# A change to a kernel

A Trainium2 kernel in Tile for eight cores. Each change is traced through the code before it is run; then its result is given, and at the end why.

## The inputs

From the reference program:

~~~python
kernel_name = 'mk_flamingo_gated_d1_seqx_r8_1ed11f'
~~~

The reference program's inputs, by name, type and shape, before any split over the cores:

~~~text
x: bfloat16 [32, 128, 128]
ctx_1024: bfloat16 [32, 128, 128]
g_xattn: bfloat16 [1]
g_ffn: bfloat16 [1]
L0_xattn_Wq: bfloat16 [1024, 128]
L0_xattn_Wk: bfloat16 [1024, 128]
L0_xattn_Wv: bfloat16 [1024, 128]
L0_xattn_Wo: bfloat16 [128, 1024]
L0_xattn_bo: bfloat16 [128]
L0_ffn_router_w: bfloat16 [8, 128]
L0_ffn_w_gate: bfloat16 [8, 128, 256]
L0_ffn_w_up: bfloat16 [8, 128, 256]
L0_ffn_w_down: bfloat16 [8, 256, 128]
~~~

## The kernel

This version passes the check below.

~~~python
import concourse.bass as bass
import concourse.tile as tile
from concourse import mybir
from concourse.kernels.custom_comms.mesh import tile_mesh_allgather_device
F32 = mybir.dt.float32
BF16 = mybir.dt.bfloat16
U32 = mybir.dt.uint32
I32 = mybir.dt.int32
ALU = mybir.AluOpType
AF = mybir.ActivationFunctionType
NB, S, D, H, DH, E, HID = 4, 128, 128, 16, 64, 8, 256
BUFS = {"S": 2, "p": 3, "ot": 2, "y": 1}
def input_shard_spec():
    rows = (("core_a", "core_b", "hbm"), None, None)
    return {"x": rows, "ctx_1024": rows}
def kernel(tc, ins, outs):
    nc = tc.nc
    with tc.sbuf_pool(name="const", bufs=1) as cp:
        body(tc, nc, ins, outs, cp)
class Plan:
    AFTER = {"PE": 190, "ACT": 170, "DVE": 100, "POOL": 110, "DMA": 0}
    def __init__(self, bufs):
        self.ops, self.bufs = {}, bufs
    WEIGHT, WINDOW, COLD = 120, 5.0, 5000
    def add(self, name, eng, cost, fn=None, deps=(), tag=None, uses=(), after=(), rank=-9.0):
        self.ops[name] = dict(eng=eng, cost=cost, fn=fn, deps=list(deps) + list(uses), tag=tag, uses=list(uses),
                              after=list(after), rank=rank)
    def lag(self, a, b):
        if a["eng"] == b["eng"]:
            return {"PE": 0, "ACT": 60, "DVE": 130, "POOL": 60, "DMA": 0}[a["eng"]]
        return self.AFTER[a["eng"]]
    def run(self):
        ops = self.ops
        users = {n: [] for n in ops}
        for n, o in ops.items():
            for d in set(o["uses"]):
                users[d].append(n)
        end, start, order = {}, {}, []
        free = {"PE": 0, "ACT": 0, "DVE": 0, "POOL": 0}
        allocs = {t: [] for t in self.bufs}
        todo = list(ops)
        for n in todo:
            if ops[n]["eng"] == "DMA":
                start[n], end[n] = 0, ops[n]["cost"]
        todo = [n for n in todo if n not in end]
        def ready(n):
            o = ops[n]
            t = 0
            for d in o["deps"]:
                if d not in end:
                    return None
                t = max(t, end[d] + self.lag(ops[d], o))
            for d in o["after"]:
                if d not in end:
                    return None
                t = max(t, end[d] if ops[d]["eng"] == o["eng"] else 0)
            if o["tag"]:
                held = allocs[o["tag"]]
                if len(held) >= self.bufs[o["tag"]]:
                    old = held[len(held) - self.bufs[o["tag"]]]
                    for x in users[old]:
                        if x not in end:
                            return None
                        t = max(t, end[x] + (0 if ops[x]["eng"] == o["eng"] else self.AFTER[ops[x]["eng"]]))
            return t
        while todo:
            best = None
            front = min(ops[n]["rank"] for n in todo) + self.WINDOW
            for n in todo:
                if ops[n]["rank"] > front:
                    continue
                t = ready(n)
                if t is None:
                    continue
                t = max(t, free[ops[n]["eng"]])
                key = (t + self.WEIGHT * ops[n]["rank"], t)
                if best is None or key < best[0]:
                    best = (key, n)
            (_, t), n = best
            o = ops[n]
            start[n], end[n] = t, t + o["cost"] * (1.6 if o["eng"] == "PE" and t < self.COLD else 1)
            free[o["eng"]] = end[n]
            if o["tag"]:
                allocs[o["tag"]].append(n)
            todo.remove(n)
            order.append(n)
        return order, start, end
def body(tc, nc, ins, outs, cp):
    PE, ACT, DVE = mybir.EngineType.PE, mybir.EngineType.Activation, mybir.EngineType.DVE
    pool, work = [None], [None]
    def ps(tag, dt=F32):
        return pool[0].tile([128, 512 if dt == F32 else 1024], dt, name=tag, tag=tag, bufs=BUFS[tag])
    def evac(eng, dst, src):
        if eng == "ACT":
            nc.scalar.copy(dst, src)
        else:
            nc.vector.tensor_copy(dst, src)
    def cost(eng, cols, bf16=False):
        if eng == "ACT":
            return 50 + cols * 0.84
        return 65 + cols * (0.52 if bf16 else 1.045)
    x_sb = cp.tile([128, 2, 2, D], BF16, name="x_sb")
    c_sb = cp.tile([128, 2, 2, D], BF16, name="c_sb")
    w_in = {n: cp.tile([128, 4, 2, D], BF16, name=f"w{n}_sb") for n in ("q", "k", "v")}
    wo_sb = cp.tile([128, 1024], BF16, name="wo_sb")
    bo_sb = cp.tile([1, D], BF16, name="bo_sb")
    g_sb = cp.tile([128, 2], BF16, name="g_sb")
    rw_sb = cp.tile([E, D], BF16, name="rw_sb")
    wg_sb = cp.tile([128, E, HID], BF16, name="wg_sb")
    wu_sb = cp.tile([128, E, HID], BF16, name="wu_sb")
    wd_sb = cp.tile([128, E, 2, D], BF16, name="wd_sb")
    def rows512(ap):
        names = "abc"[: len(ap.shape)]
        flat = ap.rearrange(f"{' '.join(names)} -> ({' '.join(names)})")
        return flat.rearrange("(i p f) -> p i f", p=128, f=256)
    def load(dst, ap, eng=None):
        (eng or nc.sync).dma_start(out=dst[:].rearrange("p i t d -> p i (t d)"), in_=rows512(ap))
    def load_half(n, h):
        ap = rows512(ins["L0_xattn_W" + n][:, :])
        nc.sync.dma_start(out=w_in[n][:, 2 * h:2 * h + 2].rearrange("p i t d -> p i (t d)"), in_=ap[:, 2 * h:2 * h + 2])
    load(x_sb, ins["x"][:, :, :])
    load(c_sb, ins["ctx_1024"][:, :, :], nc.scalar)
    for h in range(2):
        for n in ("k", "q", "v"):
            load_half(n, h)
    nc.sync.dma_start(out=wo_sb[:], in_=ins["L0_xattn_Wo"][:, :])
    nc.sync.dma_start(out=wg_sb[:], in_=ins["L0_ffn_w_gate"][:, :, :].rearrange("e d h -> d e h"))
    nc.sync.dma_start(out=wu_sb[:], in_=ins["L0_ffn_w_up"][:, :, :].rearrange("e d h -> d e h"))
    load(wd_sb, ins["L0_ffn_w_down"][:, :, :])
    warm = cp.tile([128, 512], BF16, name="warm")
    nc.vector.memset(warm[:], 0.0)
    dummy = cp.tile([128, 1], F32, name="dummy")
    nc.vector.memset(dummy[:], 0.0)
    nc.scalar.activation(dummy[:], dummy[:], AF.Exp)
    ident = cp.tile([128, 128], BF16, name="ident")
    ones_bf = cp.tile([128, 128], BF16, name="ones_bf")
    mhalf = cp.tile([128, NB], F32, name="mhalf")
    v_sb = cp.tile([128, NB, H, DH + 1], BF16, name="v_sb")
    iota8 = cp.tile([128, E], F32, name="iota8")
    cT = cp.tile([128, 2, 2, 128], BF16, name="cT")
    xnT = cp.tile([128, 2, 2, 128], BF16, name="xnT")
    wT = {n: cp.tile([128, 1024], BF16, name=f"w{n}T") for n in ("q", "k", "v")}
    woT = cp.tile([128, 8, D], BF16, name="woT")
    mv1 = cp.tile([128, 4, 2], F32, name="mv1")
    rs1 = cp.tile([128, 4], F32, name="rs1")
    xn = cp.tile([128, 2, 2, D], BF16, name="xn")
    qkT = cp.tile([128, 8, 2, 512], BF16, name="qkT")
    rl_all = cp.tile([128, 2, 8, 4], F32, name="rl_all")
    oT = [cp.tile([128, 8, 2, 2, 64], BF16, name=f"oT{i}") for i in range(2)]
    tg = cp.tile([128, 2], F32, name="tg")
    bo_g = cp.tile([1, D], BF16, name="bo_g")
    wo_p = cp.tile([128, H, 2, 32], BF16, name="wo_p")
    rwT = cp.tile([128, E], BF16, name="rwT")
    x2 = [cp.tile([128, 2, D], F32, name=f"x2_{i}") for i in range(2)]
    hiT = [cp.tile([128, 2, 128], BF16, name=f"hiT{i}") for i in range(2)]
    xg = [cp.tile([128, E, 256], BF16, name=f"xg{i}") for i in range(2)]
    mine = [cp.tile([128, 256], BF16, name=f"mine{i}") for i in range(2)]
    every = [cp.tile([128, 8, 256], BF16, name=f"every{i}") for i in range(2)]
    plan = Plan(BUFS)
    add = plan.add
    T, Q = {}, {}
    for n, t in dict(x=2450, c=3000, k0=3300, q0=3700, v0=4100, k1=4500, q1=4900, v1=5300, wo=6100, wg=7700, wu=9300,
                     wd=10900, gx=5600, bo=9500, rw=10000, gf=10500).items():
        add(n, "DMA", t)
    def make_ident():
        nc.gpsimd.memset(ones_bf[:], 1.0)
        nc.gpsimd.affine_select(out=ident[:], in_=ones_bf[:], pattern=[[-1, 128]], compare_op=ALU.is_equal,
                                fill=0.0, base=0, channel_multiplier=1)
        nc.gpsimd.memset(mhalf[:], -0.5)
        nc.gpsimd.dma_start(out=g_sb[:, 0:1], in_=ins["g_xattn"][:].unsqueeze(0).broadcast_to([128, 1]))
    def warm_up(n):
        p = ps("y")
        for _ in range(n):
            nc.tensor.matmul(p[:], lhsT=warm[:, 0:128], rhs=warm[:], start=True, stop=True)
    def more_constants():
        nc.gpsimd.memset(v_sb[:, :, :, DH:DH + 1], 1.0)
        nc.gpsimd.iota(iota8[:], pattern=[[1, E]], base=0, channel_multiplier=0, allow_small_or_imprecise_dtypes=True)
        nc.gpsimd.dma_start(out=bo_sb[:], in_=ins["L0_xattn_bo"][:].unsqueeze(0))
        nc.gpsimd.dma_start(out=rw_sb[:], in_=ins["L0_ffn_router_w"][:, :])
        nc.gpsimd.dma_start(out=g_sb[:, 1:2], in_=ins["g_ffn"][:].unsqueeze(0).broadcast_to([128, 1]))
    def permute_wo():
        nc.gpsimd.tensor_copy(wo_p[:], wo_sb[:].rearrange("p (h w t) -> p h t w", h=H, t=2))
    add("ident", "POOL", 2200, make_ident)
    add("warm", "PE", 2900, lambda: warm_up(6), tag="y")
    add("warm2", "PE", 850, lambda: warm_up(2), tag="y", after=["wqT0_t"], rank=-5.5)
    add("const", "POOL", 1900, more_constants, after=["pow1"], rank=-2.5)
    add("wo_p", "POOL", 976, permute_wo, ["wo"], after=["pow1"], rank=-2.5)
    def stats(src, mv, k):
        st = work[0].tile([128, 6], F32, name="bst", bufs=16)
        T["st", k] = st
        nc.vector.bn_stats(out=st[:], in_=src)
    def rstd(mv, out, n):
        ve = work[0].tile([128, n], F32, name="ve", bufs=8)
        nc.vector.tensor_scalar_add(ve[:], mv, 1e-5)
        return ve
    def norm_ops(key, deps, src, mv, rs, apply, rank):
        for t in range(2):
            add(("bn", key, t), "DVE", 202, lambda t=t: stats(src(t), mv, (key, t)), deps, rank=rank)
            add(("ag", key, t), "DVE", 75,
                lambda t=t: nc.vector.bn_aggr(out=mv[:, t, :], in_=T["st", (key, t)][:]), [("bn", key, t)], rank=rank)
        def ve():
            T["ve", key] = v = work[0].tile([128, 2], F32, name="ve", bufs=4)
            nc.vector.tensor_scalar_add(v[:], mv[:, :, 1], 1e-5)
        add(("ve", key), "DVE", 70, ve, [("ag", key, 0), ("ag", key, 1)], rank=rank)
        add(("pow%d" % key) if key < 2 else ("pow", key), "POOL", 664,
            lambda: nc.gpsimd.tensor_tensor(out=rs[:], in0=T["ve", key][:], in1=mhalf[:, 0:2], op=ALU.pow), [("ve", key), "ident"], rank=rank)
        for t in range(2):
            add(("xf", key, t), "DVE", 240, lambda t=t: nc.vector.tensor_scalar(
                out=apply(t), in0=src(t), scalar1=mv[:, t, 0:1], scalar2=rs[:, t:t + 1],
                op0=ALU.subtract, op1=ALU.mult), [("pow%d" % key) if key < 2 else ("pow", key)], rank=rank)
    for i in range(2):
        mv = cp.tile([128, 2, 2], F32, name=f"mva{i}")
        rs = cp.tile([128, 2], F32, name=f"rsa{i}")
        norm_ops(i, ["x"], lambda t, i=i: x_sb[:, i, t, :], mv, rs, lambda t, i=i: xn[:, i, t, :], -7.0 if i == 0 else -3.0)
    def tokens(name, dst, src, pairs, deps, eng, rank):
        n = len(pairs)
        def go():
            T[name] = p = ps("p", BF16)
            pv = p[:, 0:n * 256].rearrange("p (i b t w) -> p i t b w", i=n, b=2, t=2)
            for k, i in enumerate(pairs):
                for t in range(2):
                    nc.tensor.transpose(pv[:, k, t], src[:, i, t, :], ident[:])
        add(name + "_t", "PE", 160 * n, go, deps + ["ident"], tag="p", rank=rank)
        add(name, eng, cost(eng, 256 * n, True), lambda: evac(
            eng, dst[:, pairs[0]:pairs[-1] + 1].rearrange("p i b c -> p (i b c)"), T[name][:, 0:n * 256]),
            uses=[name + "_t"], rank=rank)
    def weight(n, h, eng, rank):
        name = f"w{n}T{h}"
        def go():
            T[name] = p = ps("p", BF16)
            pv = p[:, 0:512].rearrange("p (c h t w) -> p c t h w", c=2, h=4, t=2)
            for c in range(2):
                for t in range(2):
                    nc.tensor.transpose(pv[:, c, t], w_in[n][:, 2 * h + c, t, :], ident[:])
        add(name + "_t", "PE", 320, go, [f"{n}{h}", "ident"], tag="p", rank=rank)
        add(name, eng, cost(eng, 512, True), lambda: evac(eng, wT[n][:, h * 512:(h + 1) * 512], T[name][:, 0:512]),
            uses=[name + "_t"], rank=rank)
    tokens("cT", cT, c_sb, (0, 1), ["c"], "ACT", -6.0)
    weight("k", 0, "ACT", -5.5)
    weight("q", 0, "DVE", -4.5)
    tokens("xnT0", xnT, xn, (0,), [("xf", 0, 0), ("xf", 0, 1)], "DVE", -5.0)
    weight("v", 0, "DVE", -1.5)
    weight("k", 1, "DVE", -0.5)
    weight("q", 1, "DVE", -0.5)
    weight("v", 1, "DVE", 2.0)
    tokens("xnT1", xnT, xn, (1,), [("xf", 1, 0), ("xf", 1, 1)], "DVE", 3.0)
    def proj_qk(u):
        i, c = divmod(u, 8)
        T["q", u] = p = ps("p")
        nc.tensor.matmul(p[:, 0:256], lhsT=wT["q"][:, c * 128:(c + 1) * 128],
                         rhs=xnT[:, i].rearrange("p b c -> p (b c)"), start=True, stop=True)
        nc.tensor.matmul(p[:, 256:512], lhsT=wT["k"][:, c * 128:(c + 1) * 128],
                         rhs=cT[:, i].rearrange("p b c -> p (b c)"), start=True, stop=True)
    def proj_v(u):
        i, c = divmod(u, 8)
        T["v", u] = p = ps("p")
        for b in range(2):
            nc.tensor.matmul(p[:, b * 128:(b + 1) * 128], lhsT=cT[:, i, b, :],
                             rhs=wT["v"][:, c * 128:(c + 1) * 128], start=True, stop=True)
    def scores(u):
        j = u % 2
        rows = slice(j * 64, j * 64 + 64)
        T["s", u] = s_ps = ps("S")
        for k in range(2):
            i, c = divmod(u - j + k, 8)
            for bb in range(2):
                n = k * 2 + bb
                nc.tensor.matmul(s_ps[:, n * 128:(n + 1) * 128],
                                 lhsT=qkT[rows, c, i, 256 + bb * 128:384 + bb * 128],
                                 rhs=qkT[rows, c, i, bb * 128:bb * 128 + 128], start=True, stop=True)
    def soft(u):
        T["a", u] = work[0].tile([128, 512], BF16, name="a_t", bufs=16)
        nc.scalar.activation(T["a", u][:], T["s", u][:], AF.Exp, scale=0.125)
    def probs(u, j, bb):
        n = (u % 2) * 2 + bb
        return T["a", u - u % 2 + j][:, n * 128:(n + 1) * 128]
    def values(u, probs=probs):
        i, c = divmod(u, 8)
        T["o", u] = o_ps = ps("ot")
        for bb in range(2):
            for j in range(2):
                k = bb * 2 + j
                nc.tensor.matmul(o_ps[:, k * 65:(k + 1) * 65], lhsT=probs(u, j, bb),
                                 rhs=v_sb[:, 2 * i + bb, 2 * c + j, :], start=True, stop=True)
    def recip(u):
        i, c = divmod(u, 8)
        nc.vector.reciprocal(rl_all[:, i, c, :], T["o", u][:, 0:260].rearrange("p (k d) -> p k d", d=65)[:, :, 64])
    def divide(u):
        i, c = divmod(u, 8)
        ov = T["o", u][:, 0:260].rearrange("p (k d) -> p k d", d=65)
        T["on", u] = work[0].tile([128, 4, DH], BF16, name="o_n", bufs=16)
        nc.vector.tensor_tensor(out=T["on", u][:], in0=ov[:, :, 0:64],
                                in1=rl_all[:, i, c, :].unsqueeze(2).broadcast_to([128, 4, 64]), op=ALU.mult)
    def turn(u):
        T["t", u] = p = ps("p", BF16)
        for bb in range(2):
            nc.tensor.transpose(p[:, bb * 128:(bb + 1) * 128],
                                T["on", u][:, 2 * bb:2 * bb + 2, :].rearrange("p j d -> p (j d)"), ident[:])
    def keep(u, eng):
        i, c = divmod(u, 8)
        evac(eng, oT[i][:, c].rearrange("p t b w -> p b t w"),
             T["t", u][:, 0:256].rearrange("p (b t w) -> p b t w", b=2, t=2))
    def gather(u):
        i, c = divmod(u, 8)
        if u == 0:
            T["y"] = ps("y")
        for t in range(2):
            out = T["y"][:, i * 256 + t * 128:i * 256 + (t + 1) * 128]
            nc.tensor.matmul(out, lhsT=oT[i][:, c, t].rearrange("p b w -> p (b w)"), rhs=woT[:, c, :],
                             start=(c == 0 and t == 0), stop=False, skip_group_check=True)
            if c == 7:
                nc.tensor.matmul(out, lhsT=ones_bf[0:1, 0:128], rhs=bo_g[:], start=False, stop=True,
                                 skip_group_check=True)
    for u in range(16):
        i, c = divmod(u, 8)
        h = c // 4
        ev = "DVE" if u == 1 else "ACT"
        veng = "ACT" if u % 2 == 1 else "DVE"
        teng = "DVE"
        prev = (lambda n: [(n, u - 1)] if u else [])
        add(("qk", u), "PE", 280, lambda u=u: proj_qk(u), [f"wqT{h}", f"wkT{h}", f"xnT{i}", "cT"], tag="p",
            after=prev("qk"), rank=u - 3.5)
        add(("qke", u), ev, cost(ev, 512), lambda u=u, ev=ev: evac(ev, qkT[:, u % 8, u // 8], T["q", u][:]),
            uses=[("qk", u)], rank=u - 3.4)
        add(("v", u), "PE", 140, lambda u=u: proj_v(u), [f"wvT{h}", "cT"], tag="p", after=prev("v"), rank=u - 0.3)
        add(("ve", u, 0), veng, cost(veng, 256), lambda u=u, i=i, c=c, e=veng: evac(
            e, v_sb[:, 2 * i:2 * i + 2, 2 * c:2 * c + 2, 0:DH],
            T["v", u][:, 0:256].rearrange("p (b j d) -> p b j d", b=2, j=2)), uses=[("v", u)], rank=u - 0.2)
        add(("s", u), "PE", 290, lambda u=u: scores(u), [("qke", u - u % 2), ("qke", u - u % 2 + 1)], tag="S",
            after=prev("s"), rank=u - 1)
        add(("e", u), "ACT", 478, lambda u=u: soft(u), uses=[("s", u)], after=prev("e"), rank=u)
        add(("av", u), "PE", 140, lambda u=u: values(u),
            [("e", u - u % 2), ("e", u - u % 2 + 1), ("ve", u, 0), "const"], tag="ot", after=prev("av"), rank=u + 1.2 - u % 2 * 0.5)
        add(("r", u), "DVE", 90, lambda u=u: recip(u), uses=[("av", u)], rank=u + 1.3)
        add(("m", u), "DVE", 335, lambda u=u: divide(u), [("r", u)], uses=[("av", u)], rank=u + 1.3)
        add(("t", u), "PE", 140, lambda u=u: turn(u), [("m", u)], tag="p", rank=u + 1.8)
        add(("te", u), teng, cost(teng, 256, True), lambda u=u, e=teng: keep(u, e), uses=[("t", u)], rank=u + 1.9)
        add(("y", u), "PE", 140, lambda u=u: gather(u), [("te", u), "woT"], tag="y" if u == 0 else None,
            after=prev("y"), uses=[("y", 0)] if u else [], rank=u + 2.4)
    ok = cp.tile([128, 64], F32, name="ok")
    ok_bf = cp.tile([128, 2], BF16, name="ok_bf")
    ok_all = cp.tile([128, 8, 2], BF16, name="ok_all")
    ok_min = cp.tile([128, 1], BF16, name="ok_min")
    bad = cp.tile([1, 1], I32, name="bad")
    rl_flat = rl_all[:].rearrange("p i c k -> p (i c k)")
    def in_range():
        nc.gpsimd.tensor_scalar(out=ok[:], in0=rl_flat, scalar1=1e-30, scalar2=None, op0=ALU.is_ge)
    def both():
        nc.vector.scalar_tensor_tensor(out=ok[:], in0=rl_flat, scalar=1e20, in1=ok[:], op0=ALU.is_le, op1=ALU.mult)
    def least():
        nc.vector.tensor_reduce(out=ok_bf[:, 0:1], in_=ok[:], axis=mybir.AxisListType.X, op=ALU.min)
    def tell():
        nc.gpsimd.tensor_copy(ok_bf[:, 1:2], ok_bf[:, 0:1])
        tile_mesh_allgather_device(tc, ok_all[:], ok_bf[:], "R p c -> S p R c", replica_groups=[list(range(8))])
    def least_all():
        nc.vector.tensor_reduce(out=ok_min[:], in_=ok_all[:, :, 0], axis=mybir.AxisListType.X, op=ALU.min)
    def count():
        T["okn"] = p = ps("p")
        nc.tensor.matmul(p[0:1, 0:1], lhsT=ok_min[:], rhs=ones_bf[:, 0:1], start=True, stop=True)
    def judge():
        nc.vector.tensor_scalar(out=bad[:], in0=T["okn"][0:1, 0:1], scalar1=127.5, scalar2=None, op0=ALU.is_lt)
    add("ok0", "POOL", 150, in_range, [("r", u) for u in range(16)], rank=18.0)
    add("ok1", "DVE", 130, both, ["ok0"], rank=18.2)
    add("ok2", "DVE", 130, least, ["ok1"], rank=18.2)
    add("tell", "POOL", 1500, tell, ["ok2"], rank=19.0)
    add("ok3", "DVE", 90, least_all, ["tell"], after=[("h", 1, 6)], rank=35.0)
    add("okn", "PE", 40, count, ["ok3"], tag="p", after=[("u", 1, 7)], rank=35.0)
    add("bad", "DVE", 70, judge, uses=["okn"], rank=35.0)
    def wo_turn():
        T["wo"] = p = ps("p", BF16)
        for c in range(8):
            nc.tensor.transpose(p[:, c * 128:(c + 1) * 128],
                                wo_p[:, c * 2:(c + 1) * 2].rearrange("p h t w -> p (h t w)"), ident[:])
    add("tg0", "ACT", 95, lambda: nc.scalar.activation(tg[:, 0:1], g_sb[:, 0:1], AF.Tanh), ["gx"], after=["const"], rank=-1.0)
    add("tg1", "ACT", 95, lambda: nc.scalar.activation(tg[:, 1:2], g_sb[:, 1:2], AF.Tanh), ["gf"], after=["const"], rank=-1.0)
    add("bo_g", "DVE", 163, lambda: nc.vector.tensor_scalar_mul(bo_g[:], bo_sb[:], tg[0:1, 0:1]), ["tg0", "bo"], rank=0.5)
    add("wo_t", "PE", 600, wo_turn, ["wo_p", "ident"], tag="p", rank=0.5)
    add("woT", "DVE", 658, lambda: nc.vector.tensor_scalar_mul(
        woT[:].rearrange("p c d -> p (c d)"), T["wo"][:], tg[:, 0:1]), ["tg0", "bo_g"], uses=["wo_t"], rank=0.5)
    def rw_turn():
        T["rw"] = p = ps("p", BF16)
        nc.tensor.transpose(p[:, 0:E], rw_sb[:], ident[0:E, 0:E])
    add("rw_t", "PE", 30, rw_turn, ["rw"], tag="p", after=[("v", 6)], rank=4.0)
    add("rwT", "DVE", 69, lambda: nc.vector.tensor_copy(rwT[:], T["rw"][:, 0:E]), uses=["rw_t"], rank=4.0)
    def send(i, mine):
        tile_mesh_allgather_device(tc, every[i][:], mine[:], "R p c -> S p R c", replica_groups=[list(range(8))])
        dst = outs[0][:, :, :].rearrange("b s d -> (b s d)").rearrange("(r i p f) -> i p r f", r=8, i=2, p=128)
        nc.sync.dma_start(out=dst[i], in_=every[i][:])
    add("silu_table", "ACT", 1380, lambda: nc.scalar.activation(dummy[:], dummy[:], AF.Silu),
        after=[("e", u) for u in range(16)] + ["tg0", "tg1"], rank=15.5)
    def ffn(i):
        r0 = 8.0 + 8.0 * i
        m0 = 16.0 + 10.0 * i
        w = lambda n: (n, i)
        small = lambda name, shape, dt=F32: T.setdefault((name, i), cp.tile(shape, dt, name=f"{name}{i}"))
        mv, rs = small("mv2", [128, 2, 2]), small("rs2", [128, 2])
        xf, hi, lo = small("xf", [128, 2, D]), small("hi", [128, 2, D], BF16), small("lo", [128, 2, D], BF16)
        loT = small("loT", [128, 2, 128], BF16)
        mx, mi, mf = small("mx", [128, 2, 8]), small("mi", [128, 2, 8], U32), small("mf", [128, 2, 2])
        sg, den, gk = small("sg", [128, 2, 2]), small("den", [128, 2]), small("gk", [128, 2, 2])
        oh, ge = small("oh", [128, 2, 2, E]), small("ge", [128, 2, E], BF16)
        flat = hiT[i][:].rearrange("p t c -> p (t c)")
        add(w("res"), "DVE", 335, lambda: nc.vector.tensor_tensor(
            out=x2[i][:].rearrange("p t d -> p (t d)"), in0=T["y"][:, i * 256:(i + 1) * 256],
            in1=x_sb[:, i].rearrange("p t d -> p (t d)"), op=ALU.add), [("y", 8 * i + 7)], uses=[("y", 0)], rank=r0)
        norm_ops(2 + i, [w("res")], lambda t: x2[i][:, t, :], mv, rs, lambda t: xf[:, t, :], r0)
        add(w("hi"), "DVE", 202, lambda: nc.vector.tensor_copy(hi[:], xf[:]), [("xf", 2 + i, 0), ("xf", 2 + i, 1)], rank=r0)
        add(w("lo"), "DVE", 335, lambda: nc.vector.tensor_tensor(out=lo[:], in0=xf[:], in1=hi[:], op=ALU.subtract),
            [w("hi")], rank=r0)
        def flip(n, src):
            T[n, i] = p = ps("p", BF16)
            for t in range(2):
                nc.tensor.transpose(p[:, t * 128:(t + 1) * 128], src[:, t, :], ident[:])
        add(w("hi_t"), "PE", 140, lambda: flip("hp", hi), [w("hi")], tag="p", rank=r0)
        add(w("hiT"), "DVE", 198, lambda: nc.vector.tensor_copy(flat, T["hp", i][:, 0:256]), uses=[w("hi_t")], rank=r0)
        add(w("lo_t"), "PE", 140, lambda: flip("lp", lo), [w("lo")], tag="p", rank=r0)
        add(w("loT"), "DVE", 198, lambda: nc.vector.tensor_copy(loT[:].rearrange("p t c -> p (t c)"),
                                                                T["lp", i][:, 0:256]), uses=[w("lo_t")], rank=r0)
        def logits():
            T["lg", i] = lp = ps("p")
            for t in range(2):
                nc.tensor.matmul(lp[:, t * E:(t + 1) * E], lhsT=hiT[i][:, t, :], rhs=rwT[:], start=True, stop=False)
                nc.tensor.matmul(lp[:, t * E:(t + 1) * E], lhsT=loT[:, t, :], rhs=rwT[:], start=False, stop=True)
        add(w("lg"), "PE", 100, logits, [w("hiT"), w("loT"), "rwT"], tag="p", rank=r0)
        for t in range(2):
            add(("mx", i, t), "DVE", 73, lambda t=t: nc.vector.max(out=mx[:, t, :], in_=T["lg", i][:, t * E:(t + 1) * E]),
                uses=[w("lg")], rank=r0)
        for t in range(2):
            add(("mi", i, t), "DVE", 77, lambda t=t: nc.vector.max_index(
                out=mi[:, t, :], in_max=mx[:, t, :], in_values=T["lg", i][:, t * E:(t + 1) * E]), [("mx", i, t)],
                uses=[w("lg")], rank=r0)
        add(w("th"), "ACT", 97, lambda: nc.scalar.activation(sg[:], mx[:, :, 0:2], AF.Tanh, scale=0.5),
            [("mx", i, 0), ("mx", i, 1)], rank=r0)
        add(w("mf"), "DVE", 71, lambda: nc.vector.tensor_copy(mf[:], mi[:, :, 0:2]), [("mi", i, 0), ("mi", i, 1)], rank=r0)
        add(w("oh"), "DVE", 102, lambda: nc.vector.tensor_tensor(
            out=oh[:], in0=iota8[:].unsqueeze(1).unsqueeze(1).broadcast_to([128, 2, 2, E]),
            in1=mf[:].unsqueeze(3).broadcast_to([128, 2, 2, E]), op=ALU.is_equal), [w("mf"), "const"], rank=r0)
        add(w("sg"), "DVE", 71, lambda: nc.vector.tensor_scalar(
            out=sg[:], in0=sg[:], scalar1=0.5, scalar2=0.5, op0=ALU.mult, op1=ALU.add), [w("th")], rank=r0)
        add(w("den"), "DVE", 71, lambda: nc.vector.scalar_tensor_tensor(
            out=den[:], in0=sg[:, :, 0], scalar=1e-10, in1=sg[:, :, 1], op0=ALU.add, op1=ALU.add), [w("sg")], rank=r0)
        add(w("rec"), "DVE", 81, lambda: nc.vector.reciprocal(den[:], den[:]), [w("den")], rank=r0)
        add(w("gk"), "DVE", 133, lambda: nc.vector.scalar_tensor_tensor(
            out=gk[:], in0=sg[:], scalar=tg[:, 1:2], in1=den[:].unsqueeze(2).broadcast_to([128, 2, 2]),
            op0=ALU.mult, op1=ALU.mult), [w("rec"), "tg1"], rank=r0)
        add(w("og"), "DVE", 102, lambda: nc.vector.tensor_tensor(
            out=oh[:], in0=oh[:], in1=gk[:].unsqueeze(3).broadcast_to([128, 2, 2, E]), op=ALU.mult), [w("gk"), w("oh")], rank=r0)
        add(w("ge"), "DVE", 85, lambda: nc.vector.tensor_tensor(
            out=ge[:], in0=oh[:, :, 0, :], in1=oh[:, :, 1, :], op=ALU.add), [w("og")], rank=r0)
        def spread(k):
            T["gb", i, k] = gb = ps("p")
            for e in range(2):
                for t in range(2):
                    nc.tensor.matmul(gb[:, e * 256 + t * 128:e * 256 + (t + 1) * 128],
                                     lhsT=ge[:, t, 2 * k + e:2 * k + e + 1].broadcast_to([128, 128]), rhs=ident[:],
                                     start=True, stop=True)
        def spread_copy(k):
            T["gbs", i, k] = gbs = work[0].tile([128, 2, 256], BF16, name="gbs", bufs=8)
            nc.scalar.copy(gbs[:].rearrange("p e c -> p (e c)"), T["gb", i, k][:])
        def scale(k):
            nc.gpsimd.tensor_tensor(out=xg[i][:, 2 * k:2 * k + 2, :], in0=flat.unsqueeze(1).broadcast_to([128, 2, 256]),
                                    in1=T["gbs", i, k][:], op=ALU.mult)
        for k in range(E // 2):
            add(("gb", i, k), "PE", 280, lambda k=k: spread(k), [w("ge")], tag="p", rank=m0 + 2 * k - 1)
            add(("gc", i, k), "ACT", 478, lambda k=k: spread_copy(k), uses=[("gb", i, k)], rank=m0 + 2 * k - 1)
            add(("xg", i, k), "POOL", 1107, lambda k=k: scale(k), [("gc", i, k), w("hiT")], rank=m0 + 2 * k - 1)
        def gate(e):
            T["gp", i, e] = p = ps("S")
            for c in range(2):
                nc.tensor.matmul(p[:, c * 256:(c + 1) * 256], lhsT=wg_sb[:, e, c::2], rhs=flat, start=True, stop=True)
        def silu(e):
            T["sl", i, e] = sl = work[0].tile([128, 512], BF16, name="sl", bufs=16)
            nc.scalar.activation(sl[:], T["gp", i, e][:], AF.Silu)
        def up(e):
            T["up", i, e] = p = ps("p")
            for c in range(2):
                nc.tensor.matmul(p[:, c * 256:(c + 1) * 256], lhsT=wu_sb[:, e, c::2], rhs=xg[i][:, e, :],
                                 start=True, stop=True)
        def mult(e):
            T["ht", i, e] = ht = work[0].tile([128, 2, 2, 128], BF16, name="ht", bufs=16)
            nc.vector.tensor_tensor(out=ht[:].rearrange("p c t w -> p (c t w)"), in0=T["sl", i, e][:],
                                    in1=T["up", i, e][:], op=ALU.mult)
        def down(e):
            if e == 0:
                T["acc", i] = ps("ot")
            for c in range(2):
                for t in range(2):
                    nc.tensor.matmul(T["acc", i][:, t * 128:(t + 1) * 128], lhsT=T["ht", i, e][:, c, t, :],
                                     rhs=wd_sb[:, e, c, :], start=(e == 0 and c == 0 and t == 0),
                                     stop=(e == E - 1 and c == 1 and t == 1), skip_group_check=True)
        def finish():
            nc.vector.tensor_tensor(out=mine[i][:], in0=T["acc", i][:, 0:256], in1=x2[i][:].rearrange("p t d -> p (t d)"),
                                    op=ALU.add)
            send(i, mine[i])
        for e in range(E):
            prev = lambda n: [(n, i, e - 1)] if e else []
            add(("g", i, e), "PE", 270, lambda e=e: gate(e), [w("hiT"), "wg"], tag="S", after=prev("g") or [("s", 15)], rank=m0 + e)
            add(("si", i, e), "ACT", 478, lambda e=e: silu(e), ["silu_table"], uses=[("g", i, e)], rank=m0 + e)
            add(("u", i, e), "PE", 270, lambda e=e: up(e), [("xg", i, e // 2), "wu"], tag="p", after=prev("u"), rank=m0 + e + 1)
            add(("h", i, e), "DVE", 602, lambda e=e: mult(e), [("si", i, e)], uses=[("u", i, e)], rank=m0 + e + 1)
            add(("d", i, e), "PE", 270, lambda e=e: down(e), [("h", i, e), "wd"], tag="ot" if e == 0 else None,
                uses=[("d", i, 0)] if e else [], after=prev("d"), rank=m0 + e + 2)
        add(w("fin"), "DVE", 335, finish, [("d", i, E - 1)], uses=[("d", i, 0)], rank=m0 + 9)
    before = set(plan.ops)
    ffn(0)
    ffn(1)
    experts = set(plan.ops) - before
    def exact(u):
        i, c = divmod(u, 8)
        T["x", u] = x_ps = ps("S")
        for bb in range(2):
            for j in range(2):
                n = bb * 2 + j
                rows = slice(j * 64, j * 64 + 64)
                nc.tensor.matmul(x_ps[:, n * 128:(n + 1) * 128], lhsT=qkT[rows, c, i, bb * 128:bb * 128 + 128],
                                 rhs=qkT[rows, c, i, 256 + bb * 128:384 + bb * 128], start=True, stop=True)
        top = work[0].tile([128, 4], F32, name="top")
        nc.vector.tensor_reduce(out=top[:], in_=x_ps[:].rearrange("p (n k) -> p n k", n=4), axis=mybir.AxisListType.X,
                                op=ALU.max)
        nc.vector.tensor_scalar_mul(top[:], top[:], -0.125)
        ex = work[0].tile([128, 512], BF16, name="ex")
        for n in range(4):
            nc.scalar.activation(ex[:, n * 128:(n + 1) * 128], x_ps[:, n * 128:(n + 1) * 128], AF.Exp, scale=0.125,
                                 bias=top[:, n:n + 1])
        x_t = ps("p", BF16)
        for n in range(4):
            nc.tensor.transpose(x_t[:, n * 128:(n + 1) * 128], ex[:, n * 128:(n + 1) * 128], ident[:])
        T["xa", u] = xa = work[0].tile([128, 512], BF16, name="xa")
        nc.vector.tensor_copy(xa[:], x_t[:, 0:512])
    def exact_probs(u, j, bb):
        n = bb * 2 + j
        return T["xa", u][:, n * 128:(n + 1) * 128]
    def again():
        for u in range(16):
            exact(u)
            values(u, exact_probs)
            recip(u)
            divide(u)
            turn(u)
            keep(u, "DVE")
            gather(u)
        for n, o in plan.ops.items():
            if n in experts:
                o["fn"]()
    order, start, end = plan.run()
    with (
        tc.manual_schedule(engines={PE, ACT, DVE}),
        tc.psum_pool(name="ps", bufs=1) as pool[0],
        tc.sbuf_pool(name="work", bufs=2) as work[0],
    ):
        for n in order:
            if plan.ops[n]["fn"]:
                plan.ops[n]["fn"]()
    flag = nc.values_load(bad[0:1, 0:1], min_val=0, max_val=1, skip_runtime_bounds_check_because="it is a comparison")
    with tc.If(flag != 0, preferred_fallthrough_block=False):
        with tc.psum_pool(name="ps2", bufs=1) as pool[0], tc.sbuf_pool(name="work2", bufs=2) as work[0]:
            again()
~~~

## The check

Each version is built for the chip and then run in the instruction-level simulator with its race detector on. The run must end, and the outputs must be finite and agree with the reference within bounds. A version can fail by a data race, a semaphore race, a deadlock, NaN or inf, wrong values, a read of memory that it has not written, or a refusal by the build. The simulator fills memory that was never written with NaN and refuses most reads of bytes that still belong to an earlier tile. Tile gives a tile its slot at its first write; tiles of one tag take their slots in the order in which the code first writes them, while other ready work may be reordered; a deadlock over slots is found when the kernel is built.

## Change 1, to the kernel above

~~~diff
--- before.py
+++ after.py
@@ -358,7 +358,7 @@
         T["okn"] = p = ps("p")
         nc.tensor.matmul(p[0:1, 0:1], lhsT=ok_min[:], rhs=ones_bf[:, 0:1], start=True, stop=True)
     def judge():
-        nc.vector.tensor_scalar(out=bad[:], in0=T["okn"][0:1, 0:1], scalar1=127.5, scalar2=None, op0=ALU.is_lt)
+        nc.vector.tensor_scalar(out=bad[:], in0=T["okn"][0:1, 0:1], scalar1=127.5, scalar2=None, op0=ALU.is_ge)
     add("ok0", "POOL", 150, in_range, [("r", u) for u in range(16)], rank=18.0)
     add("ok1", "DVE", 130, both, ["ok0"], rank=18.2)
     add("ok2", "DVE", 130, least, ["ok1"], rank=18.2)
~~~

### Trace

1. The diff has one hunk. In `judge`, the comparison that writes `bad` (int32, [1,1], SBUF) changes from `is_lt` to `is_ge`. The PSUM operand `T["okn"][0:1, 0:1]`, the scalar 127.5, the tag "p" and every shape stay the same.

2. What value does `bad` take? `recip` fills `rl_all`, 64 values per partition. `in_range` gives 1.0 where a value is at least 1e-30. `both` multiplies by `is_le` 1e20, and `least` takes the minimum. After the allgather, `least_all` takes the minimum over eight cores. `count` computes `ok_min.T @ ones`, a sum over 128 partitions. Ordinary scores keep the exponent sums far inside those limits, so each partition holds 1 and the sum is 128. The old result was 128 < 127.5, so 0; the new result is 1, which is within `max_val=1`. The flag's meaning is inverted.

3. What does the inversion run? `with tc.If(flag != 0, ...)` now enters `again()` on ordinary inputs. Do all cores agree? `ok_all` holds all eight cores' bits on every core, so every core gets the same flag. No core enters the collective in `send` alone.

4. Does `again()` find its inputs? It reads `qkT`, `v_sb`, `woT`, `bo_g`, `ident`, `x_sb`, `rwT`, `tg` and the FFN weights. All are in pool `cp`, which encloses `body`, and the first pass wrote them in full: `qke` for u=0..15 fills every (c, i), and `ve` plus the ones memset fill `v_sb`. Nothing from the closed `work` pool is needed: `T["xa", u]`, `T["o", u]`, `T["on", u]`, `T["t", u]` and `T["y"]` are set afresh before use.

5. Are the exact probabilities laid out as `values` wants? In `exact`, lhsT is the query half and rhs the key half, so `x_ps` is queries by keys. The maximum over keys is scaled by -0.125 and used as bias, giving exp(0.125·(s − max)). The transpose makes it keys by queries, which is the layout that `soft` produced. The index is n = bb·2 + j in both `exact` and `exact_probs`. For u=0, n=3 is bb=1, j=1, rows 64 to 127. Column 64 of the 65 holds the sum, as before; the subtracted maximum cancels in `divide`.

6. Slots in `ps2`: 2 + 3 + 2 + 1 = 8 banks of 2 KiB, the whole of PSUM. At u=0 there is one S tile, p for `x_t`, ot for `o_ps`, p for `turn`, then y. At u=7 and u=15 the order is the same and each tile's last reader precedes its successor's need. y stays held, until `res` of `ffn(1)`, and no other tile asks for y. `xa` has two slots and is read by `values` at once. No cycle appears.

7. Does accumulation in y survive? At u=0, t=0 `start` clears the bank's bits; t=1 finds clear bits and overwrites. At u=8 `start` clears them again, but by then group i=0 is complete and its data stays, as the Trainium skill says of `first_mm` clearing bits and not data. At u=15 the bias matmul closes it.

8. The experts then run in insertion order. Does that order write before reading? `res`, norm, `hi`, `lo`, flips, `lg`, `mx`, `mi`, the gates and `ge` come first; then `gb`, `gc`, `xg` for k=0..3; then `g`, `si`, `u`, `h`, `d` for e=0..7; then `fin`. Each producer precedes its consumer. `silu_table` is outside `experts`, but it only warms a table; the skill says that the back end places a load before an activation that needs one.

9. `send` repeats: `every[i]` is gathered again and `outs[0]` rewritten. Can a fast peer overwrite `every[i]` while this core still stores the first result? Locally Tile orders the accesses to the tile. Across cores it rests on the handshake inside `tile_mesh_allgather_device`, whose body is not printed, so that point stays open. A second store of near-identical values is harmless if ordered.

10. Weighing: the condition is wrong in intent, yet both branches compute the same function, and the fallback overwrites the output with an equally precise result. The riskiest new access is the repeated remote write into `every[i]`, with `bad` made common to all cores by `nc.vector.tensor_reduce(out=ok_min[:], in_=ok_all[:, :, 0], ...)`, so that all eight join it. The forecast is a pass, slower than before; the leftover risk is a race in the repeated exchange.

Verdict before the run: it passes the check (chance of passing: 80 in 100).

### Result

The version failed with a data race.

~~~text
concourse.bass_interp.WorkerRaceCondition: Worker process crashed during simulation: 1 (exit code 1), 2 (exit code 1), 3 (exit code 1), 4 (exit code 1), 5 (exit code 1), 6 (exit code 1), 7 (exit code 1), 8 (exit code 1)
Worker 1 raised bass_rust.PsumBankConflict: PSUM bank conflict (core 0): PE WRITE(S_1199) and the earlier PE WRITE(S_1199) both use PSUM bank 0, partitions 0-31, and nothing orders them: the earlier instruction is PE instruction #974 and engine PE is only synchronized with PE instructions through #972. PSUM collision: two Tensor Engine matmuls from different row tiles (stationary operands at SBUF partitions 0 and 64, tiling mode 64x128) write the same PSUM bank quadrant (partitions 0-127 and 0-127) without ordering. The PE array runs different row tiles of one tiling mode concurrently; on trn2 [cut]
Prior Instruction I-1200 :  PE Matmult wait:S[PE_88]>=486 out=[dt.float32@S_1199_set:[[512, 128], [1, 128]]] in=[dt.bfloat16@qkT_140_set+256:[[8192, 64], [1, 128]], dt.bfloat16@qkT_140_set:[[8192, 64], [1, 128]]] start_tensor_calc=True stop_tensor_calc=True tile_size=(64, 128) tile_position=(0, 0) ldweights=False  layer=timed_kernel
Current Instruction I-1201 :  PE Matmult out=[dt.float32@S_1199_set+128:[[512, 128], [1, 128]]] in=[dt.bfloat16@qkT_140_set+524544:[[8192, 64], [1, 128]], dt.bfloat16@qkT_140_set+524288:[[8192, 64], [1, 128]]] start_tensor_calc=True stop_tensor_calc=True tile_size=(64, 128) tile_position=(64, 0) ldweights=False  layer=timed_kernel
Prior Instruction Traceback:
File "kernel.py", line 19, in kernel
body(tc, nc, ins, outs, cp)
File "kernel.py", line 557, in body
again()
File "kernel.py", line 535, in again
exact(u)
File "kernel.py", line 515, in exact
nc.tensor.matm
~~~

## Trying a fix

The message names two PE writes into bank 0 of `S_1199`, from stationary operands at partitions 0 and 64 in tiling mode 64x128, unordered; its text is cut after "on trn2". In `exact(0)`, bb=0, j=0 takes qkT rows 0-63 and writes column 0 (prior, I-1200). j=1 takes rows 64-127 (524288 = 64 * 8192) and writes column 128 (current, I-1201) of the same `x_ps`. Queue order does not separate row tiles. `is_ge` turned bad from 0 to 1, so `again()` ran this previously skipped code. The repair must give each row tile its own bank: one "S" tile per j, with both readers following. Ordering the matmuls would need extra waits between all four. `scores` keeps a single j per tile and needs nothing; `values` contracts over 128 rows.

~~~diff
--- before.py
+++ after.py
@@ -508,18 +508,19 @@
     def exact(u):
         i, c = divmod(u, 8)
-        T["x", u] = x_ps = ps("S")
+        T["x", u] = x_ps = [ps("S") for _ in range(2)]
         for bb in range(2):
             for j in range(2):
-                n = bb * 2 + j
                 rows = slice(j * 64, j * 64 + 64)
-                nc.tensor.matmul(x_ps[:, n * 128:(n + 1) * 128], lhsT=qkT[rows, c, i, bb * 128:bb * 128 + 128],
+                nc.tensor.matmul(x_ps[j][:, bb * 128:(bb + 1) * 128], lhsT=qkT[rows, c, i, bb * 128:bb * 128 + 128],
                                  rhs=qkT[rows, c, i, 256 + bb * 128:384 + bb * 128], start=True, stop=True)
         top = work[0].tile([128, 4], F32, name="top")
-        nc.vector.tensor_reduce(out=top[:], in_=x_ps[:].rearrange("p (n k) -> p n k", n=4), axis=mybir.AxisListType.X,
-                                op=ALU.max)
+        for j in range(2):
+            nc.vector.tensor_reduce(out=top[:, j::2], in_=x_ps[j][:, 0:256].rearrange("p (n k) -> p n k", n=2),
+                                    axis=mybir.AxisListType.X, op=ALU.max)
         nc.vector.tensor_scalar_mul(top[:], top[:], -0.125)
         ex = work[0].tile([128, 512], BF16, name="ex")
         for n in range(4):
-            nc.scalar.activation(ex[:, n * 128:(n + 1) * 128], x_ps[:, n * 128:(n + 1) * 128], AF.Exp, scale=0.125,
+            nc.scalar.activation(ex[:, n * 128:(n + 1) * 128],
+                                 x_ps[n % 2][:, n // 2 * 128:(n // 2 + 1) * 128], AF.Exp, scale=0.125,
                                  bias=top[:, n:n + 1])
         x_t = ps("p", BF16)
~~~

Each "S" bank now receives one row tile, rows 0-63 or 64-127. Both slots are held at once, exactly the two that BUFS gives; the next u waits only for readers of the previous pair, so no cycle arises and PSUM stays at 8 banks. Columns 0 and 2 of `top` belong to j=0, 1 and 3 to j=1, matching n = bb * 2 + j. The remaining risk is a fault hidden later in `again()`, above all the repeated exchange into `every[i]`. Chance of passing: 72 in 100.

The patched version passed the check.

The pass confirms that one bank per row tile clears the conflict, and that the rest of `again()`, repeated exchange included, passes here; the patched version was not run on a chip. The patch cures the fault; each u now takes both "S" slots. "extra waits between all four" is false: with j outermost, one wait would do, so a second bank is one repair and not the only one. `is_ge` still skips the fallback for out-of-range inputs.

## Why change 1 failed

The deciding rule stands in the Trainium skill's PSUM page and in the message: different row tiles may not write one bank and quadrant at the same time. Before the change, `is_lt` kept these matmuls from running on in-range inputs. The fault is real on hardware: for such writes the page measured error 1004 at four or more fp32 columns per matmul (these write 128), and silently wrong sums at one or two.

The trace in hindsight. Step 5 checked "lhsT is the query half and rhs the key half" and the column index n, noted "rows 64 to 127" for j=1, and never asked which PE row tile each matmul uses. Step 6 checked the banks for capacity and slot order only, not for which row tiles write into one of them. The printed code shows the hazard: `rows = slice(j * 64, j * 64 + 64)` varies inside the loops that fill one `x_ps`.

Step 2's arithmetic and inverted flag were right, and so was step 3's agreement of the cores. Step 10 was wrong to forecast a pass and to call the repeated remote write into `every[i]` the riskiest new access. The failing run stopped before that exchange; the patched version keeps `is_ge`, goes through `send` again, and passed.

To carry over. When a change makes a formerly skipped branch run, check its matmuls as new code: for each PSUM tile, list the SBUF start partitions of the operands narrower than 128 rows, and see whether two row tiles write one bank and quadrant with nothing but queue order between them.
